# Phase 3 (edge/node MLP with two layer norms): ordering of GPSIMD's refill of the double-buffered `x1b` residual against VectorE's second layer norm

A Trainium2 kernel in raw Bass, reviewed for correctness before it was run.

## The reference

~~~python
import numpy as np
import jax
import jax.numpy as jnp
def _softmax(x, axis=-1):
    return jax.nn.softmax(x, axis=axis)
def _gelu(x):
    return jax.nn.gelu(x, approximate=True)
def _silu(x):
    return jax.nn.silu(x)
def _sigmoid(x):
    return jax.nn.sigmoid(x)
def _layernorm(x, axis=-1, eps=1e-05):
    m = jnp.mean(x, axis=axis, keepdims=True)
    v = jnp.var(x, axis=axis, keepdims=True)
    return (x - m) / jnp.sqrt(v + eps)
def _scatter_add(tgt, idx, src, axis=0):
    return tgt.at[idx].add(src)
def _segment_sum(src, seg, n):
    return jax.ops.segment_sum(src, seg, n)
kernel_name = 'mk_gnn_resnorm_d4_gnn_r32_349134'
def setup_inputs(seed: int=0):
    np.random.seed(seed)
    _w = jnp.asarray
    def _rec_inputs():
        import jax
        import jax.numpy as jnp
        _gk = jax.random.key(seed)
        x = -0.0006008 + 1.001 * jax.random.normal(jax.random.fold_in(_gk, 1), (50000, 256), jnp.float32)
        src = jax.random.randint(jax.random.fold_in(_gk, 2), (25000,), 0, 50000, jnp.int32)
        dst = jax.random.randint(jax.random.fold_in(_gk, 3), (25000,), 0, 50000, jnp.int32)
        _o = jnp.argsort(dst, stable=True)
        src = src[_o]
        dst = dst[_o]
        edge_attr_256 = 2.93046e-05 + 1.00006 * jax.random.normal(jax.random.fold_in(_gk, 13), (25000, 256), jnp.float32)
        edge_attr_64 = 0.000189758 + 1.00013 * jax.random.normal(jax.random.fold_in(_gk, 14), (25000, 64), jnp.float32)
        return (x, src, dst, edge_attr_256, edge_attr_64)
    x, src, dst, edge_attr_256, edge_attr_64 = _rec_inputs()
    def _L0_gnn_setup():
        import jax, jax.numpy as jnp
        import numpy as np
        N, E, D = (10000, 10000, 256)
        BN_EPS = 1e-05
        key = jax.random.key(seed)
        ks = jax.random.split(key, 9)
        x = jax.random.normal(ks[0], (N, D), dtype=jnp.float32)
        edge_index = jax.random.randint(ks[1], (2, E), 0, N, dtype=jnp.int64)
        edge_embed = jax.random.normal(ks[2], (E, D), dtype=jnp.float32)
        s = 1.0 / np.sqrt(D)
        W1 = jax.random.uniform(ks[3], (D, D), jnp.float32, -s, s)
        b1 = jax.random.uniform(ks[4], (D,), jnp.float32, -s, s)
        gamma = jnp.ones((D,), jnp.float32)
        beta = jnp.zeros((D,), jnp.float32)
        W2 = jax.random.uniform(ks[5], (D, D), jnp.float32, -s, s)
        b2 = jax.random.uniform(ks[6], (D,), jnp.float32, -s, s)
        eps = jnp.zeros((1,), jnp.float32)
        return {'x': x, 'edge_index': edge_index, 'edge_embed': edge_embed, 'W1': W1, 'b1': b1, 'gamma': gamma, 'beta': beta, 'W2': W2, 'b2': b2, 'eps': eps}
    _L0_gnn_all = _L0_gnn_setup()
    _L0_gnn_in = {k: v for k, v in _L0_gnn_all.items() if k in ('W1', 'b1', 'gamma', 'beta', 'W2', 'b2', 'eps')}
    del _L0_gnn_all
    def _L1_gnn_setup():
        import jax, jax.numpy as jnp
        import numpy as np
        N_NODES = 50000
        N_EDGES = 25000
        NODE_IN = 256
        EDGE_OUT = 64
        GLOBAL_IN = 128
        NODE_OUT = 256
        HIDDEN = 512
        N_GRAPHS = 64
        key = jax.random.key(seed)
        ks = jax.random.split(key, 8)
        x = jax.random.normal(ks[0], (N_NODES, NODE_IN), dtype=jnp.float32)
        edge_index = jax.random.randint(ks[1], (2, N_EDGES), 0, N_NODES, dtype=jnp.int64)
        edge_attr = jax.random.normal(ks[2], (N_EDGES, EDGE_OUT), dtype=jnp.float32)
        u = jax.random.normal(ks[3], (N_GRAPHS, GLOBAL_IN), dtype=jnp.float32)
        batch = jnp.sort(jax.random.randint(ks[4], (N_NODES,), 0, N_GRAPHS, dtype=jnp.int64))
        in_dim = NODE_IN + EDGE_OUT + GLOBAL_IN
        b1s = 1.0 / np.sqrt(in_dim)
        b2s = 1.0 / np.sqrt(HIDDEN)
        W1 = jax.random.uniform(ks[5], (in_dim, HIDDEN), dtype=jnp.float32, minval=-b1s, maxval=b1s)
        b1 = jnp.zeros((HIDDEN,), dtype=jnp.float32)
        W2 = jax.random.uniform(ks[6], (HIDDEN, NODE_OUT), dtype=jnp.float32, minval=-b2s, maxval=b2s)
        b2 = jnp.zeros((NODE_OUT,), dtype=jnp.float32)
        return {'x': x, 'edge_index': edge_index, 'edge_attr': edge_attr, 'u': u, 'batch': batch, 'W1': W1, 'b1': b1, 'W2': W2, 'b2': b2}
    _L1_gnn_all = _L1_gnn_setup()
    _L1_gnn_in = {k: v for k, v in _L1_gnn_all.items() if k in ('u', 'W1', 'b1', 'W2', 'b2')}
    del _L1_gnn_all
    def _L2_gnn_setup():
        import jax, jax.numpy as jnp
        import numpy as np
        N, E, IN_DIM, H, D = (50000, 25000, 256, 8, 32)
        ALPHA = 0.2
        key = jax.random.key(seed)
        ks = jax.random.split(key, 6)
        feat = jax.random.normal(ks[0], (N, IN_DIM), dtype=jnp.float32)
        src = jax.random.randint(ks[1], (E,), 0, N, dtype=jnp.int32)
        dst = jax.random.randint(ks[2], (E,), 0, N, dtype=jnp.int32)
        W = jax.random.normal(ks[3], (IN_DIM, H * D), dtype=jnp.float32) * 0.05
        attn_l = jax.random.normal(ks[4], (H, D), dtype=jnp.float32)
        attn_r = jax.random.normal(ks[5], (H, D), dtype=jnp.float32)
        return {'feat': feat, 'src': src, 'dst': dst, 'W': W, 'attn_l': attn_l, 'attn_r': attn_r}
    _L2_gnn_all = _L2_gnn_setup()
    _L2_gnn_in = {k: v for k, v in _L2_gnn_all.items() if k in ('W', 'attn_l', 'attn_r')}
    del _L2_gnn_all
    def _L3_gnn_setup():
        import jax, jax.numpy as jnp
        import numpy as np
        N_NODES = 50000
        N_EDGES = 25000
        F_IN = 256
        HEADS = 4
        C_OUT = 64
        NEG_SLOPE = 0.2
        key = jax.random.key(seed)
        k0, k1, k2, k3, k4, k5 = jax.random.split(key, 6)
        x = jax.random.normal(k0, (N_NODES, F_IN), dtype=jnp.float32)
        edge_index = jax.random.randint(k1, (2, N_EDGES), 0, N_NODES, dtype=jnp.int64)
        s = 1.0 / np.sqrt(F_IN)
        W = jax.random.uniform(k2, (HEADS * C_OUT, F_IN), minval=-s, maxval=s, dtype=jnp.float32)
        att_src = jax.random.normal(k3, (HEADS, C_OUT), dtype=jnp.float32) * 0.1
        att_dst = jax.random.normal(k4, (HEADS, C_OUT), dtype=jnp.float32) * 0.1
        bias = jnp.zeros((HEADS * C_OUT,), dtype=jnp.float32)
        return {'x': x, 'edge_index': edge_index, 'W': W, 'att_src': att_src, 'att_dst': att_dst, 'bias': bias}
    _L3_gnn_all = _L3_gnn_setup()
    _L3_gnn_in = {k: v for k, v in _L3_gnn_all.items() if k in ('W', 'att_src', 'att_dst', 'bias')}
    del _L3_gnn_all
    return {'x': x, 'src': src, 'dst': dst, 'edge_attr_256': edge_attr_256, 'edge_attr_64': edge_attr_64, 'L0_gnn_W1': _L0_gnn_in['W1'], 'L0_gnn_b1': _L0_gnn_in['b1'], 'L0_gnn_gamma': _L0_gnn_in['gamma'], 'L0_gnn_beta': _L0_gnn_in['beta'], 'L0_gnn_W2': _L0_gnn_in['W2'], 'L0_gnn_b2': _L0_gnn_in['b2'], 'L0_gnn_eps': _L0_gnn_in['eps'], 'L1_gnn_u': _L1_gnn_in['u'], 'L1_gnn_W1': _L1_gnn_in['W1'], 'L1_gnn_b1': _L1_gnn_in['b1'], 'L1_gnn_W2': _L1_gnn_in['W2'], 'L1_gnn_b2': _L1_gnn_in['b2'], 'L2_gnn_W': _L2_gnn_in['W'], 'L2_gnn_attn_l': _L2_gnn_in['attn_l'], 'L2_gnn_attn_r': _L2_gnn_in['attn_r'], 'L3_gnn_W': _L3_gnn_in['W'], 'L3_gnn_att_src': _L3_gnn_in['att_src'], 'L3_gnn_att_dst': _L3_gnn_in['att_dst'], 'L3_gnn_bias': _L3_gnn_in['bias']}
def reference(x, src, dst, edge_attr_256, edge_attr_64, L0_gnn_W1, L0_gnn_b1, L0_gnn_gamma, L0_gnn_beta, L0_gnn_W2, L0_gnn_b2, L0_gnn_eps, L1_gnn_u, L1_gnn_W1, L1_gnn_b1, L1_gnn_W2, L1_gnn_b2, L2_gnn_W, L2_gnn_attn_l, L2_gnn_attn_r, L3_gnn_W, L3_gnn_att_src, L3_gnn_att_dst, L3_gnn_bias):
    import jax
    import jax.numpy as jnp
    def _L0_gnn_ref(x, edge_index, edge_embed, W1, b1, gamma, beta, W2, b2, eps):
        import jax, jax.numpy as jnp
        import numpy as np
        N, E, D = (10000, 10000, 256)
        BN_EPS = 1e-05
        row, col = (edge_index[0], edge_index[1])
        msg = x[col] * edge_embed
        agg = jax.ops.segment_sum(msg, row, num_segments=x.shape[0])
        h = (1.0 + eps) * x + agg
        h1 = h @ W1 + b1
        mean = jnp.mean(h1, axis=0)
        var = jnp.mean(jnp.square(h1 - mean), axis=0)
        h1 = (h1 - mean) * jax.lax.rsqrt(var + BN_EPS) * gamma + beta
        h1 = jax.nn.relu(h1)
        return h1 @ W2 + b2
    def _L1_gnn_ref(x, edge_index, edge_attr, u, batch, W1, b1, W2, b2):
        import jax, jax.numpy as jnp
        import numpy as np
        N_NODES = 50000
        N_EDGES = 25000
        NODE_IN = 256
        EDGE_OUT = 64
        GLOBAL_IN = 128
        NODE_OUT = 256
        HIDDEN = 512
        N_GRAPHS = 64
        n = x.shape[0]
        src = edge_index[0]
        sums = jax.ops.segment_sum(edge_attr, src, num_segments=n)
        counts = jax.ops.segment_sum(jnp.ones((edge_attr.shape[0],), edge_attr.dtype), src, num_segments=n)
        edge_attr_agg = sums / jnp.maximum(counts, 1.0)[:, None]
        u_expanded = u[batch]
        combined = jnp.concatenate([x, edge_attr_agg, u_expanded], axis=1)
        h = jax.nn.relu(combined @ W1 + b1)
        return h @ W2 + b2
    def _L2_gnn_ref(feat, src, dst, W, attn_l, attn_r):
        import jax, jax.numpy as jnp
        import numpy as np
        N, E, IN_DIM, H, D = (50000, 25000, 256, 8, 32)
        ALPHA = 0.2
        n = feat.shape[0]
        ft = (feat @ W).reshape(n, H, D)
        a1 = jnp.einsum('nhd,hd->nh', ft, attn_l)
        a2 = jnp.einsum('nhd,hd->nh', ft, attn_r)
        e = jax.nn.leaky_relu(a1[src] + a2[dst], negative_slope=ALPHA)
        m = jax.ops.segment_max(e, dst, num_segments=n)
        ex = jnp.exp(e - m[dst])
        s = jax.ops.segment_sum(ex, dst, num_segments=n)
        alpha = ex / s[dst]
        msg = ft[src] * alpha[:, :, None]
        out = jax.ops.segment_sum(msg, dst, num_segments=n)
        return jax.nn.elu(out.reshape(n, H * D))
    def _L3_gnn_ref(x, edge_index, W, att_src, att_dst, bias):
        import jax, jax.numpy as jnp
        import numpy as np
        N_NODES = 50000
        N_EDGES = 25000
        F_IN = 256
        HEADS = 4
        C_OUT = 64
        NEG_SLOPE = 0.2
        N = x.shape[0]
        H, C = att_src.shape
        loops = jnp.arange(N, dtype=edge_index.dtype)
        src = jnp.concatenate([edge_index[0], loops])
        dst = jnp.concatenate([edge_index[1], loops])
        h = (x @ W.T).reshape(N, H, C)
        a_s = jnp.einsum('nhc,hc->nh', h, att_src)
        a_d = jnp.einsum('nhc,hc->nh', h, att_dst)
        e = jax.nn.leaky_relu(a_s[src] + a_d[dst], NEG_SLOPE)
        m = jax.ops.segment_max(e, dst, num_segments=N)
        m = jnp.where(jnp.isfinite(m), m, 0.0)
        p = jnp.exp(e - m[dst])
        denom = jax.ops.segment_sum(p, dst, num_segments=N)
        alpha = p / (denom[dst] + 1e-16)
        msg = alpha[:, :, None] * h[src]
        out = jax.ops.segment_sum(msg, dst, num_segments=N)
        out = out.reshape(N, H * C) + bias
        out = jax.nn.elu(out) + x
        return out
    edge_index = jnp.stack([src, dst])
    batch0 = jnp.zeros((50000,), jnp.int32)
    x = _layernorm(x + _L0_gnn_ref(x, edge_index, edge_attr_256, L0_gnn_W1, L0_gnn_b1, L0_gnn_gamma, L0_gnn_beta, L0_gnn_W2, L0_gnn_b2, L0_gnn_eps), axis=-1)
    x = _layernorm(x + _L1_gnn_ref(x, edge_index, edge_attr_64, L1_gnn_u, batch0, L1_gnn_W1, L1_gnn_b1, L1_gnn_W2, L1_gnn_b2), axis=-1)
    x = _layernorm(x + _L2_gnn_ref(x, src, dst, L2_gnn_W, L2_gnn_attn_l, L2_gnn_attn_r), axis=-1)
    x = _layernorm(x + _L3_gnn_ref(x, edge_index, L3_gnn_W, L3_gnn_att_src, L3_gnn_att_dst, L3_gnn_bias), axis=-1)
    return x
_drawn_inputs = setup_inputs
def setup_inputs(seed=0):
    import zlib
    import numpy as np
    out = dict(_drawn_inputs(seed))
    spreads = {'L0_gnn_gamma': (1.0, 0.2),
     'L0_gnn_beta': (0.0, 0.1),
     'L1_gnn_b1': (0.0, 0.1),
     'L1_gnn_b2': (0.0, 0.1),
     'L3_gnn_bias': (0.0, 0.1)}
    factors = {'L0_gnn_b1': 8.0, 'L2_gnn_attn_r': 2.764, 'L3_gnn_att_src': 3.07, 'L3_gnn_att_dst': 7.865}
    for name, (base, spread) in spreads.items():
        noise = np.random.default_rng([zlib.crc32(name.encode()), seed]).standard_normal(out[name].shape)
        drawn = base * np.exp(spread * noise) if base else spread * noise
        out[name] = jnp.asarray(drawn.astype(out[name].dtype))
    for name, factor in factors.items():
        out[name] = (out[name] * factor).astype(out[name].dtype)
    return out
~~~

## The kernel before

This version failed with a data race:

~~~text
RaceCondition: Single-core race (core 0)
READ(arena) without proper synchronization with prior op WRITE(arena) which is Pool instruction #429, but this READ is only synchronized with Pool instructions through #427.
Prior Instruction I-4381 :  PL TensorTensor wait:S[p3_rB]>=2 out=[dt.float32@arena_set+9252:[[32768, 128], [1, 1024]]] in=[dt.float32@arena_set+7204:[[32768, 128], [1, 1024]], dt.float32@b2b_set:[[256, 128], [0, 4], [1, 256]]] op=AluOpType.add  update:S[p3_x1b]++1
Current Instruction I-9927 : DVE TensorScalarPtr wait:S[lnB_rs]>=1 out=[dt.float32@arena_set+14884:[[32768, 128], [1, 256]]] in=[dt.float32@arena_set+9252:[[32768, 128], [1, 256]], dt.float32@arena_set+16998:[[32768, 128], [1, 1]], dt.float32@arena_set+17010:[[32768, 128], [1, 1]]] op0=AluOpType.subtract reverse0=False op1=AluOpType.mult reverse1=False apply_transpose=False is_tensor_scalar_addr=False is_scalar_tensor_tensor=False is_tensor_tensor_scan=False negate_second_output=False  update:S[lnB_y]++1
~~~

Parts that the change does not touch are left out, as marked.

~~~python
import concourse.bass as bass
from concourse import mybir
from contextlib import ExitStack
class Step:
    def __init__(self, s, b, n):
        self.s, self.b, self.n = s, b, n
    def plus(self, d):
        t = self.b + d
        return Step(self.s + d, t % 2, self.n + t // 2)
    def known(self):
        return isinstance(self.s, int)
def run_steps(eng, total, body, start=0, peel=2):
    first, last = (start + peel + 1) // 2, (start + total - 2) // 2
    for s in range(start, 2 * first):
        body(Step(s, s % 2, s // 2))
    with eng.Fori(first, last) as n:
        body(Step(2 * n, 0, n))
        body(Step(2 * n + 1, 1, n))
    for s in range(2 * last, start + total):
        body(Step(s, s % 2, s // 2))
def at(s):
    return Step(s, s % 2, s // 2)
# ... lines 23 to 48 left out
def gnn_program(nc, x, src, dst, ea256, ea64,
# ... lines 50 to 53 left out
    ALU = mybir.AluOpType
    ACT = mybir.ActivationFunctionType
    AXX = mybir.AxisListType.X
    P = 128
    N, D = x.shape
    E, DE = ea64.shape
    HID = w1_1.shape[1]
    H2, H3 = al_2.shape[0], as_3.shape[0]
    FH = D // P
    KH = HID // P
    J = 4
    STEP = P * J
    BIG = 1.0e30
    LN_EPS = 1e-5
    SLOPE = 0.2
    NS = -(-N // STEP)
    NLAST = (N - (NS - 1) * STEP) // J
    ES = -(-E // STEP)
    ELAST = (E - (ES - 1) * STEP) // J
    assert (NS - 1) * STEP + NLAST * J == N and (ES - 1) * STEP + ELAST * J == E
    C = J * (-(-E // (P * J)))
    EFULL = E // C
    EREM = E - EFULL * C
    CS = C // J
    assert EFULL == P - 1 and EREM > 1
    TROWS = 3 * P * (-(-(N + J * P + 1) // (3 * P)))
    TW0 = D + DE + 4
    AW = 16
    TW = D + AW
    SC, MC = D, D + AW // 2
    tab0 = nc.dram_tensor("tab0", [TROWS, TW0], F32).ap()
    tab = nc.dram_tensor("tab", [N, TW], F32).ap()
    h1_d = nc.dram_tensor("h1_d", [NS, P, FH, STEP], F32).ap()
    x2_d = nc.dram_tensor("x2_d", [N, D], F32).ap()
    x3_d = nc.dram_tensor("x3_d", [N, D], F32).ap()
# ... lines 89 to 97 left out
    with ctx:
        def sb(name, shape, dt=F32):
            return ctx.enter_context(nc.sbuf_tensor(name, shape, dt))
        def sem(name):
            return ctx.enter_context(nc.semaphore(name))
# ... lines 103 to 131 left out
        IDX = sb("IDX", [P, 3, C], I32)
        NEG = sb("NEG", [P, C])
        CT = sb("CT", [P, P])
        fixg = sb("fixg", [P, 1], I32)
        fixs = sb("fixs", [P, 1], I32)
        ARENA = 32 * 1024
# ... lines 138 to 159 left out
        psum = ctx.enter_context(nc.psum_tensor("psum", [P, 8, 512], F32))
# ... lines 161 to 166 left out
        PHASES = []
# ... lines 168 to 173 left out
        NX, NC = 4, 8
# ... lines 175 to 199 left out
        PADROW = N + J * P
        NFILL = TROWS // (3 * P)
# ... lines 202 to 435 left out
        mvb = take([FH, 2])
        tA = take([FH, 1])
        p2 = {k: sem(f"p2_{k}") for k in ("h", "tr", "hT", "mm", "h1", "st", "fin", "sq")}
        NB = 4
        n_x = [sem(f"rows_in{b}") for b in range(NB)]
        n_t = [sem(f"table_in{b}") for b in range(NB)]
        n_w = [sem(f"rows_out{b}") for b in range(NB)]
        USES = [(NS + NB - 1 - b) // NB for b in range(NB)]
        def p2_sync(sp):
            r = p2
            def store(k):
                sp.wait_ge(r["h1"], FH * (k.s + 1))
                sp.dma_start(h1_d[k.s, :, :, :], h1[:, k.slot(4), :, :]).then_inc(n_w[k.slot(4)], 16)
            def body(k):
                b = k.slot(4)
                wait(sp, r["h"], k.s - 3)
                a, n = node_view(x, k)
                sp.dma_start(p2x[0:n, b, :, :], a).then_inc(n_x[b], 16)
                a, n = node_view(tab0, k, slice(0, D))
                sp.dma_start(p2a[0:n, b, :, :], a).then_inc(n_t[b], 16)
                if not (k.known() and k.s < 5):
                    store(k.plus(-5))
            run_beats(sp, NS, body, 4, peel=8)
            for s in range(NS - 5, NS):
                store(beat(s, 4))
            for b in range(4):
                sp.wait_ge(n_w[b], 16 * ((NS + 3 - b) // 4))
        def p2_vector(v):
            r = p2
            def h(k):
                b = k.slot(4)
                v.wait_ge(n_x[b], 16 * (k.turn(4) + 1))
                v.wait_ge(n_t[b], 16 * (k.turn(4) + 1))
                wait(v, r["tr"], k.s - 1)
                v.scalar_tensor_tensor(out=p2h[:, k.slot(2), :, :], in0=p2x[:, b, :, :], scalar=onepe[:, 0:1], in1=p2a[:, b, :, :],
                                       op0=ALU.mult, op1=ALU.add).then_inc(r["h"], 1)
            h(beat(0, 4))
            h(beat(1, 4))
            def body(k):
                if live(k.plus(2), NS):
                    h(k.plus(2))
                for g in range(FH):
                    v.wait_ge(r["h1"], FH * k.s + g + 1)
                    a = h1[:, k.slot(4), g, :]
                    if k.known() and k.s == NS - 1:
                        a = a.rearrange("p (j q) -> p j q", j=J)[:, :, 0:NLAST]
                    v.wait_ge(s_c["id"], 8)
                    v.bn_stats(st[:, g, k.s, :], a).then_inc(r["st"], 1)
            run_beats(v, NS, body, 4)
            v.wait_ge(r["st"], FH * NS)
            for g in range(FH):
                v.bn_aggr(mvb[:, g, :], st[:, g, :, :].rearrange("p s c -> p (s c)")).then_inc(r["fin"], 1)
            v.wait_ge(r["fin"], FH)
            v.tensor_scalar(tA, mvb[:, :, 1:2], LN_EPS, None, ALU.add).then_inc(r["fin"], 1)
            v.wait_ge(r["sq"], 1)
            v.tensor_tensor(out=bnA[:, :], in0=tA[:, :, 0], in1=colv[:, 1, :], op=ALU.mult).then_inc(r["fin"], 1)
            v.wait_ge(r["fin"], FH + 2)
            v.tensor_tensor(out=bnB[:, :], in0=mvb[:, :, 0], in1=bnA[:, :], op=ALU.mult).then_inc(r["fin"], 1)
            v.wait_ge(r["fin"], FH + 3)
            v.tensor_tensor(out=bnB[:, :], in0=colv[:, 2, :], in1=bnB[:, :], op=ALU.subtract).then_inc(r["fin"], 1)
        def p2_gpsimd(pool):
            pool.wait_ge(p2["fin"], FH + 1)
            pool.tensor_tensor(out=tA[:, :, 0], in0=tA[:, :, 0], in1=expo[:, 0:FH], op=ALU.pow).then_inc(p2["sq"], 1)
        def p2_scalar(act):
            r = p2
            def evac(k):
                b = k.slot(2)
                act.wait_ge(r["tr"], k.s + 1)
                wait(act, r["mm"], FH * (k.s - 1))
                for f in range(FH):
                    act.activation(hT[:, b, f, :], psum[:, 2 * b + f, :], ACT.Copy).then_inc(r["hT"], 1)
            evac(beat(0, 4))
            def body(k):
                if live(k.plus(1), NS):
                    evac(k.plus(1))
                wait(act, n_w[k.slot(4)], 16 * k.turn(4))
                wait(act, r["st"], FH * (k.s - 3))
                for g in range(FH):
                    act.wait_ge(r["mm"], FH * k.s + g + 1)
                    act.activation(h1[:, k.slot(4), g, :], psum[:, 4 + 2 * k.slot(2) + g, :], ACT.Identity, bias=colv[:, 0, g:g + 1]).then_inc(r["h1"], 1)
            run_beats(act, NS, body, 4)
        def p2_tensor(pe):
            r = p2
            def tr(k):
                b = k.slot(2)
                pe.wait_ge(r["h"], k.s + 1)
                wait(pe, r["hT"], FH * (k.s - 1))
                for f in range(FH):
                    for j in range(J):
                        last = pe.transpose(psum[:, 2 * b + f, j * P:(j + 1) * P], p2h[:, b, j, f * P:(f + 1) * P], ident[:, :])
                last.then_inc(r["tr"], 1)
            tr(beat(0, 4))
            def body(k):
                b = k.slot(2)
                if live(k.plus(1), NS):
                    tr(k.plus(1))
                pe.wait_ge(r["hT"], FH * (k.s + 1))
                wait(pe, r["h1"], FH * (k.s - 1))
                for g in range(FH):
                    for f in range(FH):
                        last = pe.matmul(psum[:, 4 + 2 * b + g, :], W1a[:, f, g * P:(g + 1) * P], hT[:, b, f, :],
                                         start=(f == 0), stop=(f == FH - 1))
                    last.then_inc(r["mm"], 1)
            run_beats(pe, NS, body, 4)
        def linker(eng, sm, k, per_step):
            c = [0]
            def link(ins):
                c[0] += 1
                assert c[0] <= per_step
                ins.then_inc(sm, 1)
                eng.wait_ge(sm, k.s * per_step + c[0])
            return link
        class Norm:
            def __init__(self, sems):
                self.st = take([J, 6])
                self.mv = take([J, 2])
                self.ve = take([J])
                self.rs = take([J])
                self.hold = take([1])
                self.s = sems
            def stats(self, v, k, r):
                for j in range(J):
                    v.bn_stats(self.st[:, j, :], r[:, j, :]).then_inc(self.s["st"], 1)
                wait(v, self.s["ve"], k.s)
                v.wait_ge(self.s["st"], J * (k.s + 1))
                v.memset(self.hold, 0.0)
                for j in range(J):
                    v.bn_aggr(self.mv[:, j, :], self.st[:, j, :]).then_inc(self.s["mv"], 1)
            def rstd(self, pool, k):
                pool.wait_ge(self.s["mv"], J * (k.s + 1))
                pool.tensor_tensor(out=self.ve, in0=self.mv[:, :, 1], in1=lneps[:, :], op=ALU.add).then_inc(self.s["ve"], 1)
                wait(pool, self.s["y"], J * k.s)
                pool.wait_ge(self.s["ve"], k.s + 1)
                pool.tensor_tensor(out=self.rs, in0=self.ve, in1=expo[:, :], op=ALU.pow).then_inc(self.s["rs"], 1)
            def scale(self, v, k, r, y):
                v.wait_ge(self.s["rs"], k.s + 1)
                for j in range(J):
                    v.tensor_scalar(y[:, j, :], r[:, j, :], self.mv[:, j, 0:1], self.rs[:, j:j + 1],
                                    ALU.subtract, ALU.mult).then_inc(self.s["y"], 1)
        fresh()
        p3h = take([2, FH, STEP])
        p3y = take([FH, STEP])
        p3x = take([2, J, D])
        p3e = take([2, J, DE + 4])
        em = take([J, 2, DE])
        rc = take([J])
        rA = take([J, D])
        x1 = take([2, J, D])
        x1b = take([2, J, D])
        x1T = take([FH, STEP])
        eT = take([STEP])
        hid = take([KH, STEP])
        x2 = take([2, J, D])
        lnA = Norm({k: sem(f"lnA_{k}") for k in ("st", "mv", "ve", "rs", "y")})
        lnB = Norm({k: sem(f"lnB_{k}") for k in ("st", "mv", "ve", "rs", "y")})
        p3 = {k: sem(f"p3_{k}") for k in ("y", "xb", "mmA", "rA", "mx", "rc", "em", "tr", "T", "hidw", "hidr",
                                          "x1b", "mmB", "rB")}
        p3_h = [sem(f"p3_h{b}") for b in range(2)]
        p3_x = [sem(f"p3_x{b}") for b in range(2)]
        p3_e = [sem(f"p3_e{b}") for b in range(2)]
        p3_w = [sem(f"p3_w{b}") for b in range(2)]
        p3_fill = sem("p3_fill")
        BA, BT, BR, BB = 0, 2, 3, 6
        RING = 3
        def outA(j):
            return psum[:, BA + j // 2, (j % 2) * D:(j % 2 + 1) * D]
        def outB(j):
            return psum[:, BB + j // 2, (j % 2) * D:(j % 2 + 1) * D]
        def p3_sync(sp):
            sp.wait_ge(s_c["blank"], 2)
            def store(k):
                sp.wait_ge(lnB.s["y"], J * (k.s + 1))
                a, n = node_view(x2_d, k)
                sp.dma_start(a, x2[0:n, k.b, :, :]).then_inc(p3_w[k.b], 16)
            def body(k):
                wait(sp, p3["y"], FH * (k.s - 1))
                sp.dma_start(p3h[:, k.b, :, :], h1_d[k.s, :, :, :]).then_inc(p3_h[k.b], 16)
                wait(sp, p3["rA"], 2 * (k.s - 1))
                a, n = node_view(x, k)
                sp.dma_start(p3x[0:n, k.b, :, :], a).then_inc(p3_x[k.b], 16)
                wait(sp, p3["em"], k.s - 1)
                a, n = node_view(tab0, k, slice(D, TW0))
                sp.dma_start(p3e[0:n, k.b, :, :], a).then_inc(p3_e[k.b], 16)
                a, n = node_view(tab, k)
                sp.dma_start(a, blank[0:n, :, :]).then_inc(p3_fill, 16)
                if not (k.known() and k.s < 4):
                    store(k.plus(-4))
            run_steps(sp, NS, body, peel=4)
            for s in range(NS - 4, NS):
                store(Step(s, s % 2, s // 2))
            for b in range(2):
                sp.wait_ge(p3_w[b], 16 * ((NS + 1 - b) // 2))
            sp.wait_ge(p3_fill, 16 * NS)
        def p3_gpsimd(pool):
            def xb(k):
                pool.wait_ge(p3_x[k.b], 16 * (k.n + 1))
                pool.tensor_tensor(out=p3x[:, k.b, :, :], in0=p3x[:, k.b, :, :],
                                   in1=b2a[:, :].rearrange("p (a d) -> p a d", a=1).to_broadcast([P, J, D]), op=ALU.add).then_inc(p3["xb"], 1)
            def x1_b(k):
                pool.wait_ge(lnA.s["y"], J * (k.s + 1))
                wait(pool, p3["rB"], 2 * (k.s - 1))
                pool.tensor_tensor(out=x1b[:, k.b, :, :], in0=x1[:, k.b, :, :],
                                   in1=b2b[:, :].rearrange("p (a d) -> p a d", a=1).to_broadcast([P, J, D]), op=ALU.add).then_inc(p3["x1b"], 1)
            for s in range(2):
                xb(at(s))
                lnA.rstd(pool, at(s))
                x1_b(at(s))
            xb(at(2))
            def body(k):
                if live(k.plus(2), NS):
                    lnA.rstd(pool, k.plus(2))
                lnB.rstd(pool, k)
                if live(k.plus(3), NS):
                    xb(k.plus(3))
                if live(k.plus(2), NS):
                    x1_b(k.plus(2))
            run_steps(pool, NS, body, peel=2)
        def p3_scalar(act):
            def y(k):
                act.wait_ge(p3_h[k.b], 16 * (k.n + 1))
                wait(act, p3["mmA"], J * k.s)
                for f in range(FH):
                    act.activation(p3y[:, f, :], p3h[:, k.b, f, :], ACT.Relu, bias=bnB[:, f:f + 1], scale=bnA[:, f:f + 1]).then_inc(p3["y"], 1)
            def evac(k):
                for f in range(FH):
                    act.wait_ge(p3["tr"], (FH + 1) * k.s + f + 1)
                    act.activation(x1T[:, f, :], psum[:, BT, :], ACT.Copy).then_inc(p3["T"], 1)
                act.wait_ge(p3["tr"], (FH + 1) * (k.s + 1))
                act.activation(eT, psum[:, BT, :], ACT.Copy).then_inc(p3["T"], 1)
            def relu(k):
                wait(act, p3["mmB"], J * k.s)
                for c in range(KH):
                    act.wait_ge(p3["hidw"], KH * k.s + c + 1)
                    act.activation(hid[:, c, :], psum[:, BR + c % RING, :], ACT.Relu, bias=hbias[:, c:c + 1]).then_inc(p3["hidr"], 1)
            y(at(0))
            y(at(1))
            evac(at(0))
            y(at(2))
            def body(k):
                relu(k)
                if live(k.plus(1), NS):
                    evac(k.plus(1))
                if live(k.plus(3), NS):
                    y(k.plus(3))
            run_steps(act, NS, body, peel=2)
        def p3_vector(v):
            def first(k):
                v.wait_ge(p3_e[k.b], 16 * (k.n + 1))
                v.tensor_scalar(rc, p3e[:, k.b, :, DE], 1.0, None, ALU.max).then_inc(p3["mx"], 1)
                v.wait_ge(p3["mx"], k.s + 1)
                v.reciprocal(rc, rc).then_inc(p3["rc"], 1)
                v.wait_ge(p3["rc"], k.s + 1)
                wait(v, p3["tr"], (FH + 1) * k.s)
                v.tensor_tensor(out=em, in0=p3e[:, k.b, :, 0:DE].rearrange("p j (a d) -> p j a d", a=1).to_broadcast([P, J, 2, DE]),
                                in1=rc.rearrange("p (j a d) -> p j a d", a=1, d=1).to_broadcast([P, J, 2, DE]), op=ALU.mult).then_inc(p3["em"], 1)
                v.wait_ge(p3["xb"], k.s + 1)
                for i in range(2):
                    v.wait_ge(p3["mmA"], J * k.s + 2 * i + 2)
                    v.tensor_tensor(out=rA[:, 2 * i:2 * i + 2, :], in0=psum[:, BA + i, :].rearrange("p (j d) -> p j d", j=2),
                                    in1=p3x[:, k.b, 2 * i:2 * i + 2, :], op=ALU.add).then_inc(p3["rA"], 1)
                v.wait_ge(p3["rA"], 2 * (k.s + 1))
                lnA.stats(v, k, rA)
                wait(v, p3["x1b"], k.s - 1)
                wait(v, p3["tr"], (FH + 1) * (k.s - 1))
                lnA.scale(v, k, rA, x1[:, k.b, :, :])
            def second(k):
                v.wait_ge(p3["x1b"], k.s + 1)
                wait(v, p3_w[k.b], 16 * k.n)
                for i in range(2):
                    v.wait_ge(p3["mmB"], J * k.s + 2 * i + 2)
                    v.tensor_tensor(out=x1b[:, k.b, 2 * i:2 * i + 2, :], in0=psum[:, BB + i, :].rearrange("p (j d) -> p j d", j=2),
                                    in1=x1b[:, k.b, 2 * i:2 * i + 2, :], op=ALU.add).then_inc(p3["rB"], 1)
                v.wait_ge(p3["rB"], 2 * (k.s + 1))
                lnB.stats(v, k, x1b[:, k.b, :, :])
                lnB.scale(v, k, x1b[:, k.b, :, :], x2[:, k.b, :, :])
            first(at(0))
            first(at(1))
            def body(k):
                if live(k.plus(2), NS):
                    first(k.plus(2))
                second(k)
            run_steps(v, NS, body)
        def p3_tensor(pe):
            def mmA(k):
                pe.wait_ge(p3["y"], FH * (k.s + 1))
                wait(pe, p3["rA"], 2 * k.s)
                for j in range(J):
                    for f in range(FH):
                        last = pe.matmul(outA(j), p3y[:, f, j * P:(j + 1) * P], W2a[:, f, :], start=(f == 0), stop=(f == FH - 1))
                    last.then_inc(p3["mmA"], 1)
            def tr_x(k, f):
                wait(pe, p3["T"], (FH + 1) * k.s + f)
                pe.wait_ge(lnA.s["y"], J * (k.s + 1))
                for j in range(J):
                    last = pe.transpose(psum[:, BT, j * P:(j + 1) * P], x1[:, k.b, j, f * P:(f + 1) * P], ident[:, :])
                last.then_inc(p3["tr"], 1)
            def tr_e(k):
                pe.wait_ge(p3["T"], (FH + 1) * k.s + FH)
                pe.wait_ge(p3["em"], k.s + 1)
                for j in range(J):
                    last = pe.transpose(psum[:, BT, j * P:(j + 1) * P], em[:, j, :, :].rearrange("p a d -> p (a d)"), ident[:, :])
                last.then_inc(p3["tr"], 1)
            def edges(c):
                h = (c % 2) * DE
                pe.matmul(psum[:, BR + c % RING, :], W1e[h:h + DE, c * P:(c + 1) * P], eT[h:h + DE, :], start=True, stop=False)
            def nodes(c):
                for f in range(FH):
                    last = pe.matmul(psum[:, BR + c % RING, :], W1b[:, f, c * P:(c + 1) * P], x1T[:, f, :], start=False, stop=(f == FH - 1))
                last.then_inc(p3["hidw"], 1)
            def hidden(k):
                pe.wait_ge(p3["T"], (FH + 1) * (k.s + 1))
                wait(pe, p3["hidr"], KH * k.s)
                edges(0)
                edges(1)
                nodes(0)
                nodes(1)
                pe.wait_ge(p3["hidr"], KH * k.s + 1)
                edges(2)
                edges(3)
                nodes(2)
                nodes(3)
            def mmB(k, j):
                wait(pe, p3["rB"], 2 * k.s)
                for c in range(KH):
                    if c == KH - 1:
                        pe.wait_ge(p3["hidr"], KH * (k.s + 1))
                    elif c == 0:
                        pe.wait_ge(p3["hidr"], KH * (k.s + 1) - 1)
                    last = pe.matmul(outB(j), hid[:, c, j * P:(j + 1) * P], W2b[:, c, :], start=(c == 0), stop=(c == KH - 1))
                last.then_inc(p3["mmB"], 1)
            mmA(at(0))
            mmA(at(1))
            for f in range(FH):
                tr_x(at(0), f)
            tr_e(at(0))
            def body(k):
                nxt = k.plus(1)
                hidden(k)
                if live(k.plus(2), NS):
                    mmA(k.plus(2))
                for j in range(J):
                    if live(nxt, NS):
                        if j < FH:
                            tr_x(nxt, j)
                        elif j == FH:
                            tr_e(nxt)
                    mmB(k, j)
            run_steps(pe, NS, body, peel=2)
        PHASES.append((p1_sync, p1_scalar, p1_gpsimd, p1_vector, p1_tensor))
        PHASES.append((p2_sync, p2_scalar, p2_gpsimd, p2_vector, p2_tensor))
        PHASES.append((p3_sync, p3_scalar, p3_gpsimd, p3_vector, p3_tensor))
        once = {k: sem(f"g_{k}") for k in ("zero", "end", "old", "mb", "zb", "mx", "mt", "z2", "wx", "f0", "tw", "wT", "car", "new", "fr", "fix")}
        edge2 = {k: sem(f"g_{k}") for k in
                 ("tr", "ev", "mm", "eL", "e", "q", "M", "d", "w", "sA", "s", "A", "B", "S")}
        NG = 4
        gs = [sem(f"g_g{b}") for b in range(NG)]
        sc = [sem(f"g_s{b}") for b in range(NG)]
        def edge_pass(L, xtab, H):
            fresh()
            HD = D // H
            xs = take([NG, J, D])
            xd = take([NG, J, D])
            xT = take([2, 4, P])
            row = take([NG, J, TW])
            eL = take([J, H])
            ee = take([J, H])
            qq = take([J, H])
            dd = take([2, J, H])
            ww = take([2, 2, J, H])
            tS = take([J, H])
            tB = take([2, D])
            endrow = take([TW])
            oldrow = take([TW])
            newrow = take([TW])
            zb = take([H, P])
            wT = take([H, P])
            mx = take([H])
            mt = take([H])
            f0 = take([H])
            r = dict(edge2, **once)
            T = L - 1
            S0 = (L - 2) * CS
            S1 = S0 + CS
            F0 = 2
            AHEAD = 3
            def g_sync(sp):
                pass
            def g_gpsimd(pool):
                pool.memset(row, 0.0).then_inc(r["zero"], 1)
                def gather(s):
                    wait(pool, r["tr"], J * (s - NG + 1))
                    for j in range(J):
                        c = (s - S0) * J + j
                        for n, o in ((0, xs), (1, xd)):
                            pool.indirect_dma_start(out=o[:, s % NG, j, :], out_offset=None, in_=xtab[:, :],
                                                    in_offset=bass.IndirectOffsetOnAxis(ap=IDX[:, n, c:c + 1], axis=0)).then_inc(gs[s % NG], 16)
                def scatter(s):
                    pool.wait_ge(r["S"], J * (s + 1))
                    for j in range(J):
                        c = (s - S0) * J + j
                        pool.indirect_dma_start(out=tab[:, :], out_offset=bass.IndirectOffsetOnAxis(ap=IDX[:, 2, c:c + 1], axis=0),
# ... lines 837 to 984 left out
        def node_pass(L, xin, xout, H):
            fresh()
            HD = D // H
# ... lines 988 to 1011 left out
            Z = (L - 2) * NS
# ... lines 1013 to 1236 left out
_INS = ["x", "src", "dst", "edge_attr_256", "edge_attr_64",
# ... lines 1238 to 1241 left out
def kernel(**inputs):
# ... lines 1243 to 1248 left out
    for name in _INS:
        a = np.ascontiguousarray(inputs[name])
        arrays[f"in_{name}"] = a
        args.append(nc.dram_tensor(f"in_{name}", a.shape, mb.dt.from_np(a.dtype), kind="ExternalInput").ap())
    out = nc.dram_tensor("out_x", inputs["x"].shape, mb.dt.float32, kind="ExternalOutput").ap()
# ... lines 1254 to 1257 left out
~~~

## The change

Phase 3 keeps the residual `x1 + b2` in a two-slot buffer `x1b`, which GPSIMD fills and VectorE updates in place before normalising it into `x2`. The change makes GPSIMD's `x1_b(k)` wait for `lnB.s["y"]`, the completion of the scale pass of step k-2, in place of `p3["rB"]`, the completion of that step's residual add. A slot is then refilled only after its last reader has finished, and the two-step lookahead of the pipeline stays as it was.

~~~diff
--- before.py
+++ after.py
@@ -632,9 +632,9 @@
                 pool.tensor_tensor(out=p3x[:, k.b, :, :], in0=p3x[:, k.b, :, :],
                                    in1=b2a[:, :].rearrange("p (a d) -> p a d", a=1).to_broadcast([P, J, D]), op=ALU.add).then_inc(p3["xb"], 1)
             def x1_b(k):
                 pool.wait_ge(lnA.s["y"], J * (k.s + 1))
-                wait(pool, p3["rB"], 2 * (k.s - 1))
+                wait(pool, lnB.s["y"], J * (k.s - 1))
                 pool.tensor_tensor(out=x1b[:, k.b, :, :], in0=x1[:, k.b, :, :],
                                    in1=b2b[:, :].rearrange("p (a d) -> p a d", a=1).to_broadcast([P, J, D]), op=ALU.add).then_inc(p3["x1b"], 1)
             for s in range(2):
                 xb(at(s))
~~~

## The check

The check is the build for the chip, then a run in the instruction-level simulator with its race detector on. The run must end, and the outputs must be finite and agree with the reference within bounds. The ways it can end:

A. it passes
B. a data race: two accesses to the same memory (SBUF, PSUM or DRAM) that nothing orders, a PSUM bank conflict among them
C. a semaphore race: a wait that different increments can meet, or an increment or clear that is not ordered with a wait and can change what the wait sees
D. deadlock or hang: instructions wait on each other for ever, whether the build finds the cycle, the simulator stops, or the run times out
E. NaN or inf turns up in an output or on the way
F. wrong values: finite, but they differ from the reference by more than the check allows
G. a read of memory that was never written or still holds another tile's data, or an access out of bounds
H. the build refuses the kernel: no space, an operand or instruction that the hardware rules do not allow, or a check of the builder such as low-precision accumulation
I. the chip stops the program with an error

## The review, before the run

**The reported race.** `x1_b(2)` writes `x1b` slot 0 after `rB >= 2`, while `lnB.scale(0)` still reads that slot. The new line is `wait(pool, lnB.s["y"], J * (k.s - 1))`. For k=2 it asks for 4, which is exactly the four increments of `lnB.scale(0)`. Only VectorE increments this semaphore. The earlier `bn_stats` reads and the in-place add are ordered through `st`, `mv`, `rs` and `y`. The write-after-read is closed for every k. For k=0 and k=1 the bound is not positive and the slots are fresh.

**New cycle from the wait?** None found. In GPSIMD body k, `x1_b(k+2)` needs `scale(k)`. That needs `lnB.rstd(k)`, issued earlier in the same body, and `x1_b(k)`, issued two bodies earlier. VectorE runs `first(k+2)` before `second(k)`, and `first(k+2)` needs only `x1_b` through step k+1.

**Other buffers, found safe.**
- `p3h`, `p3x`, `p3e`: reloads wait on `y`, `rA` and `em` of step k-2.
- `p3y`: rewritten after `mmA >= J*k.s`.
- `em`: rewritten after `tr >= 3*k.s`.
- `x1`: rewritten after both readers, by the `x1b` and `tr` waits before `lnA.scale`.
- `x1T`, `eT`: `evac(k+1)` follows `relu(k)`, which has waited for every `hidw` of step k.
- `hid`: `relu(k)` waits `mmB >= J*k.s`.
- `x2`: `second(k)` waits for the store of step k-2.
- `mv`, `ve`, `rs`: covered by the waits on `st`, `mv`, `ve`, `rs` and `y`.
- PSUM: banks 0-1, 2, 3-5 and 6-7 are disjoint by role. `edges(3)` reuses bank 3 after `hidr >= KH*k+1`. VectorE reads one bank of a pair while TensorE fills the other.
- Accumulation: both column groups in a bank run one after the other, so a later `start` clears no open sum.
- Last step: 84 partitions are loaded; the rest hold finite data from step 95.

**Loop bounds, the doubtful place.** `NS = ceil(50000/512) = 98`. `run_steps` computes `last = (start + total - 2) // 2 = 48`, so the `Fori(1, 48)` covers steps 2..95 and the peeled tail is 96 and 97. Two peeled tail steps allow a lookahead of two: 95+2 = 97. TensorE's `mmA(k.plus(2))` and VectorE's `first(k.plus(2))` fit.

GPSIMD has `if live(k.plus(3), NS): xb(k.plus(3))`, and ScalarE has `if live(k.plus(3), NS): y(k.plus(3))`. Inside the `Fori` the step is symbolic and the body is traced once. The Python `if` therefore cannot drop the call on the final trip only. It must be emitted, or steps 6, 8, 10 and so on would be missing.

At n=47 the second body is step 95. `Step(2n+1, 1, n).plus(3)` gives s=98, b=0, n=49.
- `xb(98)` runs `pool.wait_ge(p3_x[k.b], 16 * (k.n + 1))`, that is `p3_x[0] >= 800`.
- SP loads steps 0..97, 49 of them into slot 0, so `p3_x[0]` ends at 784.
- `y(98)` likewise waits for `p3_h[0] >= 800`, which also ends at 784.

GPSIMD stops before `x1_b(97)`. ScalarE stops before `relu(96)`, so `hidr` for step 96 never arrives. TensorE stalls in `hidden(96)`, VectorE in `second(96)`, and SP on the last stores. With an odd `NS` three steps would be peeled and the lookahead would fit; 98 is even.

The previous run stopped at `lnB.scale(0)`, so it never reached this tail. The helper `live` is not shown, but no build-time boolean can be right for both the middle and the last trip. No race is visible in steps 0..95 that would come first.

**Least trusted:** the `k.plus(3)` calls against the two-step tail of `run_steps`. The edge and node passes are mostly not shown and come after it.

A 5%, B 9%, C 2%, D 78%, E 1%, F 3%, G 1%, H 0.5%, I 0.5%

Forecast: D

## The result

The version deadlocked.

~~~text
DeadlockException: Deadlock detected!
simulate(): machine quiescent with 36 timeline(s) still parked — deadlock:
  core 0 I-10154: parked on SemWait { wait: SyncWait { sync_type: semaphore, id: 177, ant_name: Some("p3_mmB"), wait_mode: sem_ge_imm, wait_value: Some(386), wait_reg: None }, receive_overhead_ns: 7 }
  core 0 I-10156: parked on DeviceAcquire { device: Engine { engine: DVE, component: WAIT_STAGE }, role: OTHER, parts: DeviceParts { mask: 65535, mode: 0 } }
  core 0 I-10158: parked on DeviceAcquire { device: Engine { engine: DVE, component: WAIT_STAGE }, role: OTHER, parts: DeviceParts { mask: 65535, mode: 0 } }
  core 0 I-10159: parked on DeviceAcquire { device: Engine { engine: DVE, component: WAIT_STAGE }, role: OTHER, parts: DeviceParts { mask: 65535, mode: 0 } }
  core 0 I-10160: parked on DeviceAcquire { device: Engine { engine: DVE, component: WAIT_STAGE }, role: OTHER, parts: DeviceParts { mask: 65535, mode: 0 } }
  core 0 I-10161: parked on DeviceAcquire { device: Engine { engine: DVE, component: WAIT_STAGE }, role: OTHER, parts: DeviceParts { mask: 65535, mode: 0 } }
  core 0 I-10163: parked on DeviceAcquire { device: Engine { engine: DVE, component: WAIT_STAGE }, role: OTHER, parts: DeviceParts { mask: 65535, mode: 0 } }
  core 0 I-14954: parked on DeviceAcquire { device: Engine { engine: PE, component: WAIT_STAGE }, role: OTHER, parts: DeviceParts { mask: 65535, mode: 0 } }
  core 0 I-14954: parked on SemWait { wait: SyncWait { sync_type: semaphore, id: 175, ant_name: Some("p3_hidr"), wait_mode: sem_ge_imm, wait_value: Some(385), wait_reg: None }, receive_overhead_ns: 29 }
  core 0 I-14955: parked on DeviceAcquire { device: Engine { engine: PE, component: WAIT_STAGE }, role: OTHER, parts: DeviceParts { mask: 65535, mode: 0 } }
  core 0 I-14956: parked on DeviceAcquire { device: Engine { engine: PE, component: WAIT_STAGE }, role: OTHER, parts: DeviceParts { mask: 65535, mode: 0 } }
  core 0 I-14957: parked on DeviceAcquire { device: Engine { engine: PE, component: WAIT_STAGE }, role: OTHER, parts: DeviceParts { mask: 65535, mode: 0 } }
  core 0 I-14958: parked on DeviceAcquire { device: Engine { engine: PE, component: WAIT_STAGE }, role: OTHER, parts: DeviceParts { mask: 65535, mode: 0 } }
  core 0 I-14959: parked on DeviceAcquire { device: Engine { engine: PE, component: WAIT_STAGE }, role: OTHER, parts: DeviceParts { mask: 65535, mode: 0 } }
  core 0 I-14961: parked on DeviceAcquire { device: Engine { engine: PE, component: WAIT_STAGE }, role: OTHER, parts: DeviceParts { mask: 65535, mode: 0 } }
[cut]
~~~

## The repair

A later version passed the same check. Against the failing version:

~~~diff
--- before.py
+++ after.py
@@ -3,20 +3,20 @@
 from contextlib import ExitStack
 class Step:
     def __init__(self, s, b, n):
         self.s, self.b, self.n = s, b, n
     def plus(self, d):
         t = self.b + d
         return Step(self.s + d, t % 2, self.n + t // 2)
     def known(self):
         return isinstance(self.s, int)
-def run_steps(eng, total, body, start=0, peel=2):
-    first, last = (start + peel + 1) // 2, (start + total - 2) // 2
+def run_steps(eng, total, body, start=0, peel=2, tail=2):
+    first, last = (start + peel + 1) // 2, (start + total - tail) // 2
     for s in range(start, 2 * first):
         body(Step(s, s % 2, s // 2))
     with eng.Fori(first, last) as n:
         body(Step(2 * n, 0, n))
         body(Step(2 * n + 1, 1, n))
     for s in range(2 * last, start + total):
         body(Step(s, s % 2, s // 2))
 def at(s):
     return Step(s, s % 2, s // 2)
@@ -643,19 +643,19 @@
             xb(at(2))
             def body(k):
                 if live(k.plus(2), NS):
                     lnA.rstd(pool, k.plus(2))
                 lnB.rstd(pool, k)
                 if live(k.plus(3), NS):
                     xb(k.plus(3))
                 if live(k.plus(2), NS):
                     x1_b(k.plus(2))
-            run_steps(pool, NS, body, peel=2)
+            run_steps(pool, NS, body, tail=3)
         def p3_scalar(act):
             def y(k):
                 act.wait_ge(p3_h[k.b], 16 * (k.n + 1))
                 wait(act, p3["mmA"], J * k.s)
                 for f in range(FH):
                     act.activation(p3y[:, f, :], p3h[:, k.b, f, :], ACT.Relu, bias=bnB[:, f:f + 1], scale=bnA[:, f:f + 1]).then_inc(p3["y"], 1)
             def evac(k):
                 for f in range(FH):
                     act.wait_ge(p3["tr"], (FH + 1) * k.s + f + 1)
@@ -671,19 +671,19 @@
             y(at(1))
             evac(at(0))
             y(at(2))
             def body(k):
                 relu(k)
                 if live(k.plus(1), NS):
                     evac(k.plus(1))
                 if live(k.plus(3), NS):
                     y(k.plus(3))
-            run_steps(act, NS, body, peel=2)
+            run_steps(act, NS, body, tail=3)
         def p3_vector(v):
             def first(k):
                 v.wait_ge(p3_e[k.b], 16 * (k.n + 1))
                 v.tensor_scalar(rc, p3e[:, k.b, :, DE], 1.0, None, ALU.max).then_inc(p3["mx"], 1)
                 v.wait_ge(p3["mx"], k.s + 1)
                 v.reciprocal(rc, rc).then_inc(p3["rc"], 1)
                 v.wait_ge(p3["rc"], k.s + 1)
                 wait(v, p3["tr"], (FH + 1) * k.s)
                 v.tensor_tensor(out=em, in0=p3e[:, k.b, :, 0:DE].rearrange("p j (a d) -> p j a d", a=1).to_broadcast([P, J, 2, DE]),
@@ -774,19 +774,19 @@
                 if live(k.plus(2), NS):
                     mmA(k.plus(2))
                 for j in range(J):
                     if live(nxt, NS):
                         if j < FH:
                             tr_x(nxt, j)
                         elif j == FH:
                             tr_e(nxt)
                     mmB(k, j)
-            run_steps(pe, NS, body, peel=2)
+            run_steps(pe, NS, body)
         PHASES.append((p1_sync, p1_scalar, p1_gpsimd, p1_vector, p1_tensor))
         PHASES.append((p2_sync, p2_scalar, p2_gpsimd, p2_vector, p2_tensor))
         PHASES.append((p3_sync, p3_scalar, p3_gpsimd, p3_vector, p3_tensor))
         once = {k: sem(f"g_{k}") for k in ("zero", "end", "old", "mb", "zb", "mx", "mt", "z2", "wx", "f0", "tw", "wT", "car", "new", "fr", "fix")}
         edge2 = {k: sem(f"g_{k}") for k in
                  ("tr", "ev", "mm", "eL", "e", "q", "M", "d", "w", "sA", "s", "A", "B", "S")}
         NG = 4
         gs = [sem(f"g_g{b}") for b in range(NG)]
         sc = [sem(f"g_s{b}") for b in range(NG)]
~~~

## Which parts matter

Each of these was run through the same check:

- only the part of the repair at lines 12 to 13 (from `def run_steps(eng, total, body, start=0, peel=2):`) of the failing version: deadlocked, as before
- only the part of the repair at lines 783 to 783 (from `run_steps(pe, NS, body, peel=2)`) of the failing version: deadlocked, as before
- the repair without its part at lines 652 to 652 (from `run_steps(pool, NS, body, peel=2)`) of the failing version: deadlocked, as before
- the repair without its part at lines 680 to 680 (from `run_steps(act, NS, body, peel=2)`) of the failing version: deadlocked, as before
- the repair without its part at lines 783 to 783 (from `run_steps(pe, NS, body, peel=2)`) of the failing version: passed the check

## Why

**The fault.** `run_steps` computes `last = (start + total - 2) // 2`, so it unrolls only two or three steps after the loop. Phase 3 has NS = ceil(50000/512) = 98 steps. GPSIMD, ScalarE, VectorE and TensorE use peel=2, which gives `first` = 1 and `last` = 48. The `Fori` body runs n = 1..47, which is steps 2..95, and steps 96 and 97 are unrolled.

Two calls look three steps ahead: `xb(k.plus(3))` in `p3_gpsimd` and `y(k.plus(3))` in `p3_scalar`. Inside the `Fori` the step is an expression, so the body is built once and `if live(k.plus(3), NS):` cannot drop the call on one trip. On the last trip, the second body is step 95 and asks for step 98. `Step.plus` gives it b = 0 and n = 49.

**What each engine waits for.**
- ScalarE, still inside the loop after `relu(95)` and `evac(96)`, reaches `act.wait_ge(p3_h[k.b], 16 * (k.n + 1))`, that is `p3_h[0] >= 800`. SP loads slot 0 for steps 0, 2, ..., 96, which is 49 loads and 784. `relu(96)` stands later in ScalarE's code, in the unrolled tail.
- TensorE is past its loop, in `hidden(96)`, at `pe.wait_ge(p3["hidr"], KH * k.s + 1)` = 4·96 + 1 = 385. This is the wait printed for I-14954. After `relu(95)` the semaphore stands at 384, and the next increment belongs to `relu(96)`.
- VectorE is in `second(96)`, waiting `p3["mmB"]` for 4·96 + 2 = 386, as printed for I-10154. `mmB(96, 1)` comes after `hidden(96)` in TensorE's code.
- GPSIMD parks in its own last trip, at `p3_x[0] >= 800` inside `xb(98)`. `x1_b(97)` and `lnB.rstd(96)` stand after that point.

The root is therefore not a cycle. Two waits ask for a 50th load of slot 0 that no engine issues, and the other engines stop behind them.

**The repair.** The `tail` parameter and `tail=3` in the GPSIMD and ScalarE calls give `last` = (98 − 3)//2 = 47. The loop then ends at step 93, whose lookahead of three is step 96. Steps 94..97 are unrolled with known step numbers, so `live` can drop steps 98 and above. This cures the fault, because the impossible calls are no longer emitted.

The runs of parts agree:
- The new signature alone leaves the default at 2 and deadlocks.
- Without the GPSIMD call's part it still deadlocks. By the code, `lnB.rstd(96)` is then never reached and `lnB.scale(96)` waits for it.
- Without the ScalarE call's part it also deadlocks. Each of the two calls is enough to stop the phase.
- The TensorE line only drops `peel=2`, which is the default. Without that part the repair passes, so it has nothing to do with the fault.

**The reviewed change.** The wait on `lnB.s["y"]` stays in the passing version, so it is not the cause. The loop arithmetic was the same before it. The earlier run ended in a race at a read that waits `lnB_rs` for 1, which is step 0, so it never reached the tail.

**Not settled.** The list is cut before any ScalarE or GPSIMD entry, so their parked waits are derived from the code. The body of `live` is not printed. Whether the partial runs stopped at the same instructions is not shown.

## On a chip

It would hang a chip too: the semaphores of slot 0 end at 784, the waits ask for 800, and no instruction supplies the rest. This rests on the arithmetic of the code and on the Trainium skill's page "Debugging Trainium Hangs", which lists unsatisfiable semaphore waits among the causes of a hang and says that an execution which outlives its limit is reported as `NRT_TIMEOUT` or as status 1204. No chip run is shown.

## The review in hindsight

The review was right. The deciding step was to set the lookahead of each call against the number of unrolled tail steps, with NS = 98 put in: "At n=47 the second body is step 95. `Step(2n+1, 1, n).plus(3)` gives s=98, b=0, n=49." From there it counted 49 loads into slot 0, 784 against 800, for both `p3_x[0]` and `p3_h[0]`.

Its predictions "TensorE stalls in `hidden(96)`, VectorE in `second(96)`" match the printed waits for 385 and 386. It also noted that an odd `NS` would have unrolled three steps, which explains why the helper can look sound.

It treated the reviewed line as correct and kept searching past it. The repair keeps that line.

## What to carry to other kernels

In a software pipeline with a traced loop, compare the longest lookahead in the body with the number of steps unrolled after the loop, for every engine and for the real trip count and its parity. A build-time test such as `if live(...)` cannot switch off a call for only the last trip of a runtime loop. When a change removes an early failure, check the rest of the program as if for the first time, since the earlier run may never have got there. If several engines share the same loop helper, fix each one whose lookahead is too long, because here either one left over still stopped the kernel.
